# A change to a kernel

A Trainium2 kernel in raw Bass. Each change is traced through the code before it is run; then its result is given, and at the end why.

## The inputs

The reference program's inputs, by name, type and shape:

~~~text
x: float32 [8, 256, 512]
ctx_1024: float32 [8, 256, 256]
fside_BxSx2_0: float32 [8, 256, 2]
g_xattn: float32 [2]
g_ffn: float32 [2]
L0_xattn_Wq: float32 [512, 512]
L0_xattn_Wkv: float32 [256, 1024]
L0_xattn_Wout: float32 [512, 512]
L0_xattn_bout: float32 [512]
L0_ffn_w_gate: float32 [16, 512]
L0_ffn_wg: float32 [16, 512, 352]
L0_ffn_wu: float32 [16, 512, 352]
L0_ffn_wd: float32 [16, 352, 512]
L0_ffn_sg: float32 [512, 704]
L0_ffn_su: float32 [512, 704]
L0_ffn_sd: float32 [704, 512]
L1_xattn_Wq: float32 [512, 512]
L1_xattn_bq: float32 [512]
L1_xattn_Wk: float32 [256, 512]
L1_xattn_bk: float32 [512]
L1_xattn_Wv: float32 [256, 512]
L1_xattn_bv: float32 [512]
L1_xattn_Wkv_dca: float32 [256, 1024]
L1_xattn_bkv_dca: float32 [1024]
L1_xattn_qn_w: float32 [32]
L1_xattn_qn_b: float32 [32]
L1_xattn_kn_w: float32 [32]
L1_xattn_kn_b: float32 [32]
L1_xattn_kn_dca_w: float32 [32]
L1_xattn_kn_dca_b: float32 [32]
L1_xattn_Wo: float32 [512, 512]
L1_xattn_bo: float32 [512]
L1_ffn_gate_w: float32 [8, 512]
L1_ffn_W: float32 [512, 512]
L1_ffn_atoms: float32 [64, 4096]
L1_ffn_expert_atom_weights: float32 [8, 64]
L1_ffn_importance: float32 [8, 4096]
L1_ffn_mask_idx: int32 [4096]
~~~

## The kernel

This version passes the check below. Parts that the changes do not touch are left out, as marked.

~~~python
from contextlib import ExitStack
import numpy as np
import concourse.bass as bass
from concourse import mybir
F32 = mybir.dt.float32
F32R = mybir.dt.float32r
BF16 = mybir.dt.bfloat16
I32 = mybir.dt.int32
U32 = mybir.dt.uint32
ALU = mybir.AluOpType
ACT = mybir.ActivationFunctionType
AX = mybir.AxisListType
P = 128
D = 512
KD = D // P
CD = 256
KC = CD // P
B = 8
S = 256
T = B * S
NT = T // P
BT = S // P
# ... lines 23 to 32 left out
    def __init__(self, filled, freed, items, before=0):
        assert items % len(filled) == 0 and before % len(filled) == 0
        self.before = before // len(filled)
        self.filled, self.freed, self.k, self.per = filled, freed, len(filled), items // len(filled)
# ... lines 37 to 49 left out
    def sem(name):
        taken.append(nc.alloc_semaphore(prefix + name))
        return taken[-1]
    return sem
def r32(ap):
    return ap.bitcast(F32)
# ... lines 56 to 67 left out
        eng.scalar_tensor_tensor(out=y, in0=a, scalar=1.5, in1=y, op0=ALU.add, op1=ALU.mult).then_inc(sem, c.inc())
def layer_norm_scales(eng, sem, c, x, st, w, out, tiles=slice(0, NT)):
# ... lines 70 to 73 left out
def layer_norm_scalars(eng, sem, c, st, w, out, tiles=slice(0, NT)):
# ... lines 75 to 80 left out
    eng.scalar_tensor_tensor(out=w[1], in0=w[1], scalar=0.25, in1=w[1],
                             op0=ALU.mult, op1=ALU.mult).then_inc(sem, c.inc())
    eng.wait_ge(sem, c.now)
    eng.scalar_tensor_tensor(out=w[0], in0=w[0], scalar=1.0 / D, in1=w[1],
                             op0=ALU.mult, op1=ALU.add).then_inc(sem, c.inc())
# ... lines 86 to 90 left out
    eng.scalar_tensor_tensor(out=out[:, :, 1], in0=w[2], scalar=-0.5, in1=w[3],
                             op0=ALU.mult, op1=ALU.mult).then_inc(sem, c.inc())
# ... lines 93 to 97 left out
        sem = semaphores(nc, ctx, "su_")
# ... lines 99 to 117 left out
        sem = semaphores(nc, ctx, name)
# ... lines 119 to 153 left out
def rope_tables(nc, ctx, pos, CS):
    HALF = 4
# ... lines 156 to 160 left out
    sb = lambda name, shape, dt=F32: ctx.enter_context(nc.sbuf_tensor(name, shape, dt))
# ... lines 162 to 165 left out
    sem = semaphores(nc, ctx, "rt_")
# ... lines 167 to 187 left out
        eng.scalar_tensor_tensor(out=A, in0=U, scalar=-HI, in1=A, op0=ALU.mult, op1=ALU.add).then_inc(vdone, c.inc())
        eng.wait_ge(vdone, c.now)
        eng.scalar_tensor_tensor(out=A, in0=U, scalar=-LO, in1=A, op0=ALU.mult, op1=ALU.add).then_inc(vdone, c.inc())
# ... lines 191 to 208 left out
def rope_attention(nc, core, ctx_d, pos, Wq, Wkv, Wout, bout, gate, add_column, columns_added):
    H, HD = 32, 16
    R = 2 * HD
    PAIRS = H // 2
    HALF = PAIRS // 2
    QUADS = H // 4
# ... lines 215 to 218 left out
    NP_, NPT = 4, 10
    NW_ = 3
    VW = 3 * HD
# ... lines 222 to 232 left out
    ROTATED = ("q0", "k0", "q1", "k1")
# ... lines 234 to 237 left out
    def pieces(s):
        found = []
# ... lines 240 to 255 left out
    with ExitStack() as ctx:
        sb = lambda name, shape, dt=F32: ctx.enter_context(nc.sbuf_tensor("a_" + name, shape, dt))
        sem = semaphores(nc, ctx, "a_")
# ... lines 259 to 261 left out
        brow, blow, bias = sb("brow", [1, D]), sb("blow", [1, D], F32R), sb("bias", [2, D], F32R)
# ... lines 263 to 265 left out
        xT, cT = sb("xT", [P, KD, S]), sb("cT", [P, KC, S])
        rot, tmp = sb("rot", [P, 2, D]), sb("tmp", [P, 2, D])
        hlq, hlk = sb("hlq", [P, 2, H, 2, HD]), sb("hlk", [P, 2, H, 2, HD])
        qT, qS, kT = [sb(n, [P, QUADS, S], F32R) for n in ("qT", "qS", "kT")]
        V = [sb(f"V{i}", [P, BT, PAIRS * VW]) for i in range(2)]
        nm = sb("nm", [P, 4, 2, BT])
        den, rec = sb("den", [P, H, BT]), sb("rec", [P, H, BT])
        Pr = sb("P", [P, NP_, BT, S])
        PT = sb("PT", [P, NPT, BT, S])
# ... lines 275 to 277 left out
        SC = [ctx.enter_context(nc.psum_tensor(f"a_SC{i}", [P, 512], F32)) for i in range(2)]
# ... lines 279 to 283 left out
        consts, vseq = sem("consts"), sem("vseq")
        ctx_loaded, xn_ready = sem("ctx_loaded"), sem("xn_ready")
        Wf, We = sem("W_filled"), [sem(f"W_free{i}") for i in range(NW_)]
        parts_done, rotated, hi_done, lo_done = sem("parts_done"), sem("rotated"), sem("hi_done"), sem("lo_done")
        scored = [sem(f"scored{j}") for j in range(2)]
        topped, exp_done = sem("topped"), [sem(f"exp_done{j}") for j in range(2)]
        rec_done, swapped = sem("rec_done"), [sem(f"swapped{i}") for i in range(2)]
        turned, pt_done = [sem(f"turned{j}") for j in range(2)], [sem(f"pt_done{j}") for j in range(2)]
        weighted_done, rec_wide, rec_turned, att_ready = [
            sem(n) for n in ("weighted_done", "rec_wide", "rec_turned", "att_ready")]
# ... lines 294 to 296 left out
        def bank(it):
            return W[number[it] % NW_]
        def filled(eng, it):
            eng.wait_ge(Wf, number[it] + 1)
        def freed(it):
            return We[number[it] % NW_], 1
        def is_freed(eng, it):
            eng.wait_ge(We[number[it] % NW_], number[it] // NW_ + 1)
        def ge(eng, s_, n):
            if n > 0:
                eng.wait_ge(s_, n)
        def until_scored(eng, b, block_):
            for j in range(2):
                ge(eng, scored[j], PAIRS * (b - 1) + HALF * (block_ + 1))
# ... lines 311 to 313 left out
        def unit_target(n):
            t, i = int(n[1]), "ab".index(n[-1])
            dst = qT if n[0] == "q" else kT
# ... lines 317 to 327 left out
        def _(eng):
# ... lines 329 to 333 left out
            def exchange(b, i):
                for t in range(BT):
                    is_freed(eng, (b, f"q{t}" + "ab"[i]))
                quads = slice(QUADS // 2 * i, QUADS // 2 * (i + 1))
                for r in range(0, P, HD):
                    src = r + HD if r % R == 0 else r - HD
                    eng.dma_start(r32(qS[r:r + HD, quads, :]), r32(qT[src:src + HD, quads, :])).then_inc(swapped[i], 16)
# ... lines 341 to 389 left out
        def _(eng):
# ... lines 391 to 417 left out
            def rotate(b, n):
# ... lines 419 to 421 left out
                src = w[:, :].rearrange("p (h a i) -> p h a i", h=H, i=2)
# ... lines 423 to 483 left out
        def _(eng):
# ... lines 485 to 526 left out
            def values(b, n):
                filled(eng, (b, n))
                ge(eng, weighted_done, NO * (b - 1))
                eng.activation(V[b % 2][:, int(n[1]), :].rearrange("p (a c e) -> p a c e", c=3, e=HD)[:, :, 0:3:2, :],
                               bank((b, n))[:, :].rearrange("p (a c e) -> p a c e", c=2, e=HD),
                               ACT.Copy).then_inc(*freed((b, n)))
# ... lines 533 to 554 left out
        def _(eng):
            def free(it):
                ge(eng, We[number[it] % NW_], number[it] // NW_)
            def turn(it, srcs):
                free(it)
                at = 0
                for s_ in srcs:
                    m = eng.transpose(bank(it)[:, at:at + P], s_, core.ident[:, :])
                    at += P
                m.then_inc(Wf, 1)
            def product(it, terms, i, j, with_bias=False):
                if i == 0:
                    free(it)
                last = j == len(terms)
                for k in range(i, j):
                    m = eng.matmul(bank(it)[:, :], terms[k][0], terms[k][1], start=(k == 0),
                                   stop=(k == len(terms) - 1 and not with_bias))
                if last and with_bias:
                    eng.wait_ge(bias_set, 3)
                    eng.wait_ge(bias_in, 16)
                    m = eng.matmul(bank(it)[:, :], ones[:, :], bias[:, :], start=False, stop=True)
                if last:
                    m.then_inc(Wf, 1)
            def item(b, n, i0, i1):
                it = (b, n)
                tok = lambda t: slice(t * P, (t + 1) * P)
# ... lines 581 to 597 left out
                if n[0] in "qk":
                    i, q0 = ROTATED.index(n[0:2]), QUADS // 2 * "ab".index(n[-1])
                    eng.wait_ge(lo_done, 4 * b + i + 1)
# ... lines 601 to 608 left out
            def scores(g):
                b, p = g // PAIRS, g % PAIRS
                if p % HALF == 0:
# ... lines 612 to 614 left out
                    eng.wait_ge(swapped["ab".index(i)], 16 * (P // HD) * (b + 1))
                for j in range(2):
                    ge(eng, exp_done[j], g)
                for t in range(BT):
                    for half, q in enumerate((qT, qS)):
                        for j in range(2):
# ... lines 621 to 623 left out
                            if t == BT - 1 and half == 1:
                                m.then_inc(scored[j], 1)
# ... lines 626 to 634 left out
            def weighted(n):
# ... lines 636 to 654 left out
                m.then_inc(weighted_done, 1)
# ... lines 656 to 672 left out
def expert_ffn(nc, core, w_gate, wg, wu, wd, sg, su, sd, gate, Wq, Wk, Wv, Wkv_dca, Wo):
    E, K, I = wg.shape[0], 4, wg.shape[2]
# ... lines 675 to 701 left out
    def ge(eng, sem, n):
        if n > 0:
            eng.wait_ge(sem, n)
    xn_rows = nc.dram_tensor("b_xn_rows", [T + BLOCK, D], F32, kind="Internal").ap()
    y_rows = nc.dram_tensor("b_y_rows", [T + BLOCK, D], F32, kind="Internal").ap()
    core.xn_rows, core.y_rows = xn_rows, y_rows
    slots = nc.dram_tensor("b_slots", [PADS + BLOCK, 2], F32, kind="Internal").ap()
    with ExitStack() as ctx:
        sb = lambda n, shape, dt=F32: ctx.enter_context(nc.sbuf_tensor("b_" + n, shape, dt))
        sem = semaphores(nc, ctx, "b_")
# ... lines 712 to 744 left out
        R = ctx.enter_context(nc.psum_tensor("b_R", [P, 512], F32))
# ... lines 746 to 756 left out
        consts = sem("consts")
# ... lines 758 to 783 left out
        def _(eng):
            def weights(s, g_, u_, d_):
# ... lines 786 to 790 left out
                eng.dma_start(r[:, GATE + UP:GATE + UP + 2 * D].rearrange("p (j n) -> p j n", j=2),
                              d_[0:2 * P, :].rearrange("(j p) n -> p j n", p=P)).then_inc(raw_in[s % 2], 16)
                eng.dma_start(r[0:TAIL, GATE + UP + 2 * D:RAW], d_[2 * P:I, :]).then_inc(raw_in[s % 2], 16)
# ... lines 794 to 869 left out
        def _(eng):
            for i in range(2):
                eng.memset(raw[i][:, 0:GATE].rearrange("p (k n) -> p k n", k=KD)[:, :, I:GE], 0.0).then_inc(cleared, 1)
                eng.memset(raw[i][:, GATE + UP + 2 * D:RAW], 0.0).then_inc(cleared, 1)
# ... lines 874 to 1029 left out
        def _(eng):
            def split_high(s, i):
# ... lines 1032 to 1036 left out
                eng.activation(wh[s % 2][:, cols], raw[s % 2][:, cols], ACT.Copy).then_inc(w_hi, 1)
            def copy_out(v):
# ... lines 1039 to 1043 left out
                eng.activation(ysb[:, v % RING, :], Y[v % 2][:, :], ACT.Copy).then_inc(y_free, 1)
            def tokens_high(v):
                eng.wait_ge(turned, v + 1)
                ge(eng, up_done, v - 1)
                eng.activation(xh[:, v % 2].rearrange("p k n -> p (k n)"), XT[:, :], ACT.Copy).then_inc(x_hi, 1)
            def acts_high(v):
                eng.wait_ge(a_turned, v + 1)
                ge(eng, y_done, v - 1)
                eng.activation(ah[:, v % 2, :], AT[:, 0:J * P], ACT.Copy).then_inc(a_hi, 1)
# ... lines 1053 to 1060 left out
            eng.activation(raw[0][:, 0:GATE].rearrange("p (k n) -> p k n", k=KD)[:, :, I:GE],
                           R[:, 0:KD * E].rearrange("p (k n) -> p k n", k=KD), ACT.Copy).then_inc(gw_ready, 1)
# ... lines 1063 to 1066 left out
            for u in range(-2, NU + 1):
# ... lines 1068 to 1086 left out
                if u == 22:
                    eng.wait_ge(plan_turned, 1)
                    eng.activation(plan_i[:, :, :].rearrange("o a n -> o (a n)"), R[0:1, 0:128],
                                   ACT.Copy).then_inc(plan_known, 1)
        @block.vector
        def _(eng):
# ... lines 1093 to 1107 left out
            def tokens_low(v):
                eng.wait_ge(x_hi, v + 1)
                ge(eng, up_done, v - 1)
                eng.tensor_tensor(xl[:, v % 2].rearrange("p k n -> p (k n)"), XT[:, :],
                                  r32(xh[:, v % 2]).rearrange("p k n -> p (k n)"), ALU.subtract).then_inc(x_lo, 1)
            def acts_low(v):
                eng.wait_ge(a_hi, v + 1)
                ge(eng, y_done, v - 1)
                eng.tensor_tensor(al[:, v % 2, :], AT[:, 0:J * P], r32(ah[:, v % 2, :]), ALU.subtract).then_inc(a_lo, 1)
# ... lines 1117 to 1217 left out
            def centre_next(i):
# ... lines 1219 to 1229 left out
                eng.tensor_scalar(next_mean[:, :], next_mean[:, :], float(h) / D, None, ALU.mult).then_inc(vseq, c.inc())
# ... lines 1231 to 1277 left out
def normed_attention(nc, core, weights, ctx_d, bq, bk, bv, bkv_dca, qn_w, qn_b, kn_w, kn_b,
                     kn_dca_w, kn_dca_b, bo_d, gate):
    H, HD = 16, 32
    DCA = 16
    MAIN = S - DCA
    MT = MAIN - P
    R = 64
    PAIRS = H // 2
    HALF = PAIRS // 2
    LEAD = 2
    QH = 4
    NQ = H // QH
    NP_, NPT = 6, 6
    NW_ = 3
    SCALE = 1.0 / HD ** 0.5
    END = B * PAIRS
    ITEMS_AT = {-17: ("C", "X0", "X1"), -16: ("Q0",), -15: ("Q1",), -14: ("K1",), -13: ("K0",),
# ... lines 1295 to 1300 stand in the diff
    NORMED = ("q0", "q1", "k1", "k0")
    SQUARED_AT = {-15: 0, -14: 1, -13: 2, -12: 3}
    SUMMED_AT = {-14: 0, -13: 1, -12: 2, -11: 3}
    SCALED_AT = {-11: 0, -10: 1, -9: 2, -8: 3}
    HIGH_AT = {-10: 0, -9: 1, -8: 2, -7: 3}
    LOW_AT = {-9: 0, -8: 1, -7: 2, -6: 3}
    def items(s):
        found = []
        for b in range(B):
# ... lines 1310 to 1315 stand in the diff
    number = {}
    for s_ in range(FIRST, LAST):
        for it_ in items(s_):
            number[it_] = len(number)
    with ExitStack() as ctx:
        sb = lambda name, shape, dt=F32: ctx.enter_context(nc.sbuf_tensor("c_" + name, shape, dt))
        sem = semaphores(nc, ctx, "c_")
        wq, wo = weights[:, 0:4, :], weights[:, 12:16, :]
# ... lines 1324 to 1342 stand in the diff
        Pr = sb("P", [P, NP_, BT, S])
# ... lines 1344 to 1349 stand in the diff
        SC = [ctx.enter_context(nc.psum_tensor(f"c_SC{i}", [P, 512], F32)) for i in range(2)]
        T = [ctx.enter_context(nc.psum_tensor(f"c_T{i}", [P, 512], F32)) for i in range(2)]
        O = ctx.enter_context(nc.psum_tensor("c_O", [P, 512], F32))
        cleared, rows_in, ln_in = [sem(n) for n in ("cleared", "rows_in", "ln_in")]
        x_first, x_second, x_rest, bias_set = [sem(n) for n in ("x_first", "x_second", "x_rest", "bias_set")]
        consts, vseq = sem("consts"), sem("vseq")
        first_scales, all_scales = [sem(n) for n in ("first_scales", "all_scales")]
        ctx_loaded, xn_ready = sem("ctx_loaded"), sem("xn_ready")
        Wf, We = sem("W_filled"), [sem(f"W_free{i}") for i in range(NW_)]
# ... lines 1359 to 1365 stand in the diff
        turned, pt_done = [sem(f"turned{j}") for j in range(2)], [sem(f"pt_done{j}") for j in range(2)]
        weighted_done, rec_wide, rec_turned, att_ready = [
            sem(n) for n in ("weighted_done", "rec_wide", "rec_turned", "att_ready")]
        block = ctx.enter_context(nc.Block())
        X = core.Xa
        def bank(it):
            return W[number[it] % NW_]
        def filled(eng, it):
            eng.wait_ge(Wf, number[it] + 1)
        def freed(it):
            return We[number[it] % NW_], 1
        def is_freed(eng, it):
            eng.wait_ge(We[number[it] % NW_], number[it] // NW_ + 1)
        def ge(eng, s_, n):
            if n > 0:
                eng.wait_ge(s_, n)
        def until_scored(eng, b, block_):
# ... lines 1383 to 1391 stand in the diff
            return v.rearrange("p (h e) -> p h e", e=HD)
        def by_scalar(n):
            return n[1] == "0"
        NLN = 8
        @block.sync
        def _(eng):
            def context(b):
                if b:
                    filled(eng, (b - 1, "C"))
                for t in range(BT):
# ... lines 1402 to 1416 stand in the diff
                eng.dma_start(brow[r:r + 2, kind, :], src.partition_broadcast(2)).then_inc(rows_in, 16)
            for half, b_ in enumerate((bk, bv)):
                v = b_.rearrange("(h s e) -> s h e", s=2, e=HD)
                cols = slice(half * D // 2, (half + 1) * D // 2)
                for s in range(2):
                    eng.dma_start(brow[0:2, 1 + s, cols].rearrange("p (h e) -> p h e", e=HD),
                                  v[s].partition_broadcast(2)).then_inc(rows_in, 16)
            eng.dma_start(X[:, BT:2 * BT, :], kept(1)).then_inc(x_second, 16)
            for b in range(2, B):
                eng.dma_start(X[:, BT * b:BT * (b + 1), :], kept(b)).then_inc(x_rest, 16)
            for c, (a, b_) in enumerate(((qn_w, qn_b), (kn_w, kn_b))):
                for i, v in enumerate((a, b_)):
                    eng.dma_start(lnc[:, c, i, :], v.partition_broadcast(P)).then_inc(ln_in, 16)
            for i, (v, d) in enumerate(((kn_w, kn_dca_w), (kn_b, kn_dca_b))):
                eng.dma_start(lnc[0:MT, 2, i, :], v.partition_broadcast(MT)).then_inc(ln_in, 16)
                eng.dma_start(lnc[MT:P, 2, i, :], d.partition_broadcast(DCA)).then_inc(ln_in, 16)
            for s in range(FIRST, LAST):
                for b in range(B):
# ... lines 1435 to 1451 stand in the diff
                if b:
                    filled(eng, (b - 1, "X1"))
                    eng.wait_ge(all_scales, min(b, 2))
                else:
                    eng.wait_ge(first_scales, 1)
                for t in range(BT):
                    i = BT * b + t
                    eng.tensor_scalar(xn[:, t, :], X[:, i, :], lnsc[:, i, 0:1], lnsc[:, i, 1:2],
# ... lines 1460 to 1465 stand in the diff
                x = cen[:, n, :].rearrange("p (h e) -> p h e", e=HD)
                case = (0, 0, 2, 1)[n]
                eng.wait_ge(spread, b + 1)
# ... lines 1469 to 1504 left out
        def _(eng):
# ... lines 1506 to 1515 left out
            def scales(first, last):
                eng.wait_ge(vseq, c.now)
                layer_norm_scales(eng, vseq, c, X, st, llw, lnsc, slice(first, last))
# ... lines 1519 to 1523 left out
            eng.scalar_tensor_tensor(out=low_row[:, :], in0=one(1), scalar=-1.0, in1=one(3),
                                     op0=ALU.mult, op1=ALU.subtract).then_inc(vseq, c.inc())
            eng.tensor_tensor(second_row[:, :], one(2), one(3), ALU.add).then_inc(vseq, c.inc())
# ... lines 1527 to 1541 stand in the diff
            eng.wait_ge(x_second, 16)
            scales(BT, 2 * BT)
            eng.sem_inc(all_scales, 1)
            def top(g, j):
                eng.wait_ge(scored[j], g + 1)
                v = SC[j][:, :].rearrange("p (t k) -> p t k", t=BT)
                eng.tensor_reduce(nm[:, g % 4, j, :, 0], v[:, :, 0:MAIN], AX.X, ALU.max, negate=True)
                eng.tensor_reduce(nm[:, g % 4, j, :, 1], v[:, :, MAIN:S], AX.X, ALU.max,
# ... lines 1550 to 1553 left out
                eng.tensor_tensor(Pr[:, (2 * g + j) % NP_, :, MAIN:S], v[:, :, MAIN:S],
                                  nm[:, g % 4, j, :, 1].unsqueeze(2).to_broadcast([P, BT, DCA]), ALU.add).then_inc(shifted, 1)
            def denominators(g):
# ... lines 1557 to 1559 left out
                eng.tensor_reduce(den[:, h:h + 2, :, 1], Pr[:, i:i + 2, :, MAIN:S], AX.X, ALU.add).then_inc(vseq, c.inc())
                eng.wait_ge(vseq, c.now)
                eng.reciprocal(rec[:, h:h + 2, :, :], den[:, h:h + 2, :, :]).then_inc(rec_done, 1)
            def turned_back(g):
                eng.wait_ge(turned[0], g + 1)
                ge(eng, weighted_done, (g - NPT // 2) // 2 + 1)
                eng.tensor_copy(PT[:, 2 * g % NPT, :, :].rearrange("p t s -> p (t s)"), T[0][:, :]).then_inc(pt_done[0], 1)
            def squares_summed(b, n):
# ... lines 1568 to 1570 left out
                eng.tensor_reduce(ss[:, n * H:(n + 1) * H], sq[:, n % 2, :].rearrange("p (h e) -> p h e", h=H),
# ... lines 1572 to 1578 left out
                eng.wait_ge(vseq, c.now)
                eng.sem_inc(spread, 1)
            def low_part(b, n):
                eng.wait_ge(hi_done, 4 * b + n + 1)
# ... lines 1583 to 1589 stand in the diff
                b, q = n // NQ, n % NQ
                eng.wait_ge(rec_turned, n + 1)
                if b >= 2:
                    filled(eng, (b - 2, "O1"))
                eng.tensor_tensor(aT[b % 2][:, q, :], O[:, 0:S], recT[:, n % 2, :], ALU.mult).then_inc(att_ready, 1)
            def add_out(b, t):
                xx = X[:, BT * b + t, :]
                filled(eng, (b, f"O{t}"))
                eng.scalar_tensor_tensor(out=xx, in0=bank((b, f"O{t}"))[:, :], scalar=gate, in1=xx,
                                         op0=ALU.mult, op1=ALU.add).then_inc(*freed((b, f"O{t}")))
            def out_stats(b, t):
                is_freed(eng, (b, f"O{t}"))
                eng.bn_stats(core.st[:, BT * b + t, :], X[:, BT * b + t, :])
            for s in range(FIRST, LAST):
# ... lines 1604 to 1620 left out
                if s in STATS_AT:
                    eng.wait_ge(x_rest, 16 * (B - 2))
# ... lines 1623 to 1641 left out
        def _(eng):
            def exponentials(g, j):
# ... lines 1644 to 1648 left out
                for t in range(BT):
                    e = eng.activation(Pr[:, i, t, 0:MAIN], SC[j][:, t * S:t * S + MAIN], ACT.Exp,
                                       bias=nm[:, g % 4, j, t, 0:1], accum_out=den[:, h, t, 0:1])
                if j == 0:
                    e.then_inc(exp_done[0], 1)
                else:
                    v = Pr[:, i - 1:i + 1, :, MAIN:S]
                    eng.activation(v, v, ACT.Exp).then_inc(exp_done[1], 1)
            def turned_back(g):
                eng.wait_ge(turned[1], g + 1)
                ge(eng, weighted_done, (g - NPT // 2) // 2 + 1)
                eng.activation(PT[:, (2 * g + 1) % NPT, :, :].rearrange("p t s -> p (t s)"), T[1][:, :],
                               ACT.Copy).then_inc(pt_done[1], 1)
            def turned_denominators(n):
                eng.wait_ge(weighted_done, n + 1)
                ge(eng, att_ready, n - 1)
                eng.activation(recT[:, n % 2, :], O[:, S:2 * S], ACT.Copy).then_inc(rec_turned, 1)
# ... lines 1666 to 1677 stand in the diff
                if b:
                    filled(eng, (b - 1, "Q1"))
                eng.activation(xT[:, :, t * P:(t + 1) * P], bank((b, n))[:, :].rearrange("p (k n) -> p k n", k=KD),
                               ACT.Copy).then_inc(*freed((b, n)))
            def deviations(b, n):
# ... lines 1683 to 1689 stand in the diff
                eng.wait_ge(scaled, 4 * b + n + 1)
                if b:
                    w = NORMED[n]
                    filled(eng, (b - 1, w + "b"))
# ... lines 1694 to 1707 stand in the diff
                if 0 <= s + 1 < END:
                    exponentials(s + 1, 0)
                    exponentials(s + 1, 1)
                if s % 2 == 0 and 4 <= s <= END + 2:
                    turned_denominators((s - 4) // 2)
                for b, n in items(s):
                    if n[0] in "qk" and by_scalar(n):
# ... lines 1715 to 1720 stand in the diff
                        deviations(b, n)
                    if n[0] == "V":
                        values(b, n)
                for b, n in due(s, HIGH_AT):
                    high_part(b, n)
        @block.tensor
        def _(eng):
            def free(it):
                ge(eng, We[number[it] % NW_], number[it] // NW_)
            def turn(it, srcs):
                free(it)
                at = 0
                for s_ in srcs:
                    m = eng.transpose(bank(it)[:, at:at + P], s_, core.ident[:, :])
                    at += P
                m.then_inc(Wf, 1)
            def product(it, terms, tile, kind):
                free(it)
                n = 0
                for lhs, rhs in terms:
                    eng.matmul(bank(it)[:, :], lhs, rhs, start=(n == 0), stop=False)
                    n += 1
                eng.wait_ge(bias_set, 3)
                eng.matmul(bank(it)[:, :], flags[:, tile, :], bias[:, kind, :], start=False, stop=True).then_inc(Wf, 1)
            def side(k, i):
                return wkv[:, k, :].rearrange("p (h s e) -> p s h e", s=2, e=HD)[:, i]
            def item(b, n):
                it = (b, n)
                tok = lambda t: slice(t * P, (t + 1) * P)
                if n == "C":
                    eng.wait_ge(ctx_loaded, (b + 1) * 32)
                    turn(it, [ctxb[:, t, tok(k)] for t in range(BT) for k in range(KC)])
                if n[0] == "X":
                    t = int(n[1])
                    eng.wait_ge(xn_ready, BT * b + t + 1)
                    turn(it, [xn[:, t, tok(k)] for k in range(KD)])
                if n[0] == "Q":
# ... lines 1758 to 1770 stand in the diff
                    turn(it, [hlq[:, i, 2 * p:2 * p + 2, :, :].rearrange("p h s e -> p (h s e)")
                              for p in range(p0, p0 + HALF)])
                if n[0] == "k":
                    i, p0 = NORMED.index(n[0:2]), HALF * "ab".index(n[-1])
                    eng.wait_ge(lo_done, 4 * b + i + 1)
                    turn(it, [hlk[:, i - 2, 2 * p:2 * p + 2, :, :].rearrange("p h s e -> p (h s e)")
                              for p in range(p0, p0 + HALF)])
                if n[0] == "O":
                    t = int(n[1])
                    eng.wait_ge(att_ready, NQ * (b + 1))
                    product(it, [(aT[b % 2][:, k, tok(t)], wo[:, k, :]) for k in range(KD)], 0, 3)
# ... lines 1782 to 1801 stand in the diff
                    ge(eng, pt_done[j], g)
                    for k in range(BT):
                        for t in range(BT):
                            m = eng.transpose(T[j][:, k * S + t * P:k * S + (t + 1) * P],
                                              Pr[:, (2 * g + j) % NP_, t, k * P:(k + 1) * P], core.ident[:, :])
                    m.then_inc(turned[j], 1)
            def weighted(n):
                b, q = n // NQ, n % NQ
                o = O
# ... lines 1811 to 1816 stand in the diff
                    eng.wait_ge(pt_done[j], 2 * n + 2)
                for t in range(BT):
                    eng.transpose(o[:, S + t * P:S + (t + 1) * P],
                                  recw[:, n % 2, t, :, :].rearrange("p h e -> p (h e)"), core.ident[:, :])
                for k in range(BT):
                    for j in range(QH):
                        h = QH * q + j
                        m = eng.matmul(o[HD * j:HD * (j + 1), 0:S], V[b % 2][:, k, h * HD:(h + 1) * HD],
                                       PT[:, (QH * n + j) % NPT, k, :], start=(k == 0), stop=(k == BT - 1))
                m.then_inc(weighted_done, 1)
# ... lines 1827 to 1838 left out
    eng.indirect_dma_start(out=table, out_offset=bass.IndirectOffsetOnAxis(ap=core.place_rows[:, c:c + 1], axis=0),
                           in_=core.place_sums[:, c, :], in_offset=None, compute_op=ALU.add).then_inc(scattered, 16)
def scatter_tables(nc, core, x, W, atoms, eaw, importance, mask_idx, table):
    E, A = eaw.shape
    NS = mask_idx.shape[0]
    C = NS // P
    H = D
    NP = 3
    NW = 512
    with ExitStack() as ctx:
        sb = lambda n, shape, dt=F32: ctx.enter_context(nc.sbuf_tensor("st_" + n, shape, dt))
        sem = semaphores(nc, ctx, "st_")
# ... lines 1851 to 1870 left out
        HALF = C // 2
# ... lines 1872 to 1877 left out
        consts, vseq, aseq, eq_ready, eqm_ready, parts_ready, tb_done, delta_done, delta_used, wT_done, summed = [
            sem(n) for n in ("consts", "vseq", "aseq", "eq_ready", "eqm_ready", "parts_ready", "tb_done", "delta_done",
                             "delta_used", "wT_done", "summed")]
# ... lines 1881 to 1903 left out
        def _(eng):
            eng.memset(zeros[:, :], 0.0).then_inc(consts, 1)
            eng.memset(ones[:, :], 1.0).then_inc(consts, 1)
            eng.iota(dump_i[:, :], pattern=[[1, C]], base=H * H, channel_multiplier=C).then_inc(consts, 1)
            for i in range(2):
                half = slice(i * HALF, (i + 1) * HALF)
                eng.wait_ge(eq_ready, i + 1)
                eng.affine_select(out=eqm[:, half, :], in_=eq[:, half, :], compare_op=ALU.is_gt, fill=0.0, base=0,
                                  pattern=[[0, HALF], [1, P]], channel_multiplier=-1).then_inc(eqm_ready, 1)
        @block.scalar
        def _(eng):
            def widen(k):
                eng.wait_ge(w_turned, k + 1)
                eng.activation(wide[:, k], wb[k % 3][:, :].unsqueeze(2).to_broadcast([P, H, E]), ACT.Copy).then_inc(wide_ready, 1)
            eng.wait_ge(vseq, 1)
            eng.activation(ea[:, :], ea[:, :], ACT.Exp, bias=m1[:, 0:1], accum_out=s1[:, 0:1]).then_inc(aseq, 1)
            eng.wait_ge(tb_done, 1)
            eng.activation(eaT[:, :], tb[:, :], ACT.Copy).then_inc(aseq, 1)
# ... lines 1922 to 1927 left out
        def _(eng):
# ... lines 1929 to 1936 left out
            rows = row_i[:, :].rearrange("p (q c) -> p c q", c=C)
            for i in range(2):
                half = slice(i * HALF, (i + 1) * HALF)
# ... lines 1940 to 2018 left out
def routed_maps(nc, core, gate_w, table, out):
    E, K = gate_w.shape[0], 2
# ... lines 2021 to 2029 left out
    C = 3
    CONSTS = 8
    assert NR <= 64 and PADS == P * BLOCK and SPARE <= 8
    def ge(eng, sem, n):
        if n > 0:
            eng.wait_ge(sem, n)
    xn_rows = core.xn_rows
    y_rows = nc.dram_tensor("d_y_rows", [K * T + PADS + SPARE * BLOCK, D], F32, kind="Internal").ap()
    slots = nc.dram_tensor("d_slots", [PADS + SPARE * BLOCK, C], F32, kind="Internal").ap()
    with ExitStack() as ctx:
        sb = lambda n, shape, dt=F32: ctx.enter_context(nc.sbuf_tensor("d_" + n, shape, dt))
        sem = semaphores(nc, ctx, "d_")
# ... lines 2042 to 2051 left out
        before, s8 = sb("before", [P, NG, E], BF16), sb("s8", [P, E])
# ... lines 2053 to 2071 left out
        R = ctx.enter_context(nc.psum_tensor("d_R", [P, 512], F32))
# ... lines 2073 to 2078 left out
        empty_set, slots_cleared, consts, vseq = [sem(n) for n in ("empty_set", "slots_cleared", "consts", "vseq")]
        xn_ready, turned, copied, lg_done, lg_copied, lg_turned = [
            sem(n) for n in ("xn_ready", "turned", "copied", "lg_done", "lg_copied", "lg_turned")]
# ... lines 2082 to 2093 left out
        def map_rows(eng, k):
            eng.dma_start(M[:, k % 2].rearrange("p r e -> p (r e)"),
                          table[k * P * D:(k + 1) * P * D, :].rearrange("(p r) e -> p (r e)", p=P)).then_inc(m_in[k], 16)
# ... lines 2097 to 2099 left out
        def _(eng):
# ... lines 2101 to 2127 left out
            for q in range(NG):
                for k in range(K):
                    rows = y_rows[k * T + q * GT * P:k * T + (q + 1) * GT * P, :]
                    eng.dma_start(choice(k, q), rows.rearrange("(t p) d -> p t d", p=P)).then_inc(parts_in[q], 16)
# ... lines 2132 to 2191 left out
        def _(eng):
# ... lines 2193 to 2198 left out
            def logits(g):
                eng.wait_ge(gw_ready, 1)
                eng.wait_ge(copied, GT * (g + 1))
# ... lines 2202 to 2274 left out
        def _(eng):
            def tokens_copied(t):
# ... lines 2277 to 2279 left out
                eng.activation(xT[:, g % 2, :, t % GT * P:(t % GT + 1) * P],
                               XT[t % 2][:, :].rearrange("p (k n) -> p k n", k=KD), ACT.Copy).then_inc(copied, 1)
            def logits_copied(g):
                eng.wait_ge(lg_done, g + 1)
                ge(eng, lg_turned, g - 1)
                eng.activation(lgT[:, g % 2, :], LGT[:, :], ACT.Copy).then_inc(lg_copied, 1)
# ... lines 2286 to 2288 left out
            def experts_first(k):
                eng.wait_ge(m_in[k], 16)
                eng.activation(Me[:, 0:E // 2, k, :], M[:, k % 2, :, 0:E // 2].rearrange("p r e -> p e r"),
                               ACT.Copy).then_inc(m_first, 1)
            def rows_copied_(r):
                eng.wait_ge(rows_turned, r + 1)
                ge(eng, y_done, r - 1)
                eng.activation(xT[:, r % 2, :, 0:P], XT[r % 2][:, :].rearrange("p (k n) -> p k n", k=KD),
                               ACT.Copy).then_inc(rows_copied, 1)
            eng.wait_ge(gw_turned, 1)
            eng.activation(gwT[:, :, :].rearrange("p k e -> p (k e)"), R[:, 0:KD * E], ACT.Copy).then_inc(gw_ready, 1)
# ... lines 2300 to 2310 left out
            eng.activation(plan_i[:, :, :].rearrange("o a n -> o (a n)"), R[0:1, 0:128], ACT.Copy).then_inc(plan_known, 1)
# ... lines 2312 to 2316 left out
        def _(eng):
# ... lines 2318 to 2344 left out
            def weights(g):
# ... lines 2346 to 2466 left out
    core = Core()
    table = nc.dram_tensor("table", [D * D + mask_idx.shape[0], atom_weights.shape[0]], F32, kind="Internal").ap()
    with ExitStack() as ctx:
        core.X = ctx.enter_context(nc.sbuf_tensor("X", [P, NT, D], F32))
        core.ident = ctx.enter_context(nc.sbuf_tensor("ident", [P, P], F32))
        core.gates = ctx.enter_context(nc.sbuf_tensor("gates", [P, 4], F32))
        core.st = ctx.enter_context(nc.sbuf_tensor("st", [P, NT, 6], F32))
# ... lines 2474 to 2485 left out
        core.Xa = ctx.enter_context(nc.sbuf_tensor("Xa", [P, NT, D], F32))
# ... lines 2487 to 2507 left out
~~~

## The check

Each version is built for the chip and then run in the instruction-level simulator with its race detector on. The run must end, and the outputs must be finite and agree with the reference within bounds. A version can fail by a data race, a semaphore race, a deadlock, NaN or inf, wrong values, a read of memory that it has not written, or a refusal by the build. The simulator fills memory that was never written with NaN and refuses most reads of bytes that still belong to an earlier tile.

## Change 1, to the kernel above

~~~diff
--- before.py
+++ after.py
@@ -1295,6 +1295,9 @@
                 -6: ("q0a", "q1a"), -5: ("k1a",), -4: ("k0a", "V1"), -2: ("q0b", "q1b"),
                 -1: ("k1b", "V0"), 0: ("k0b",), 13: ("O0",), 14: ("O1",)}
     LAST_AT = {11: ("O0",), 12: ("O1",)}
+    DCA_AT = {-17: ("D",), -16: ("E",), -15: ("F",)}
+    DCA_TILE = 2
+    COPIES = {"q": 4, "k": 8}
     FIRST, LAST = -20, END + 5
     TOKENS, SPREAD = -20, -11
     STATS_AT, SCALES = {-11: 4, -10: 8, -9: 12}, -8
@@ -1310,6 +1313,7 @@
             at = s - PAIRS * b
             named = ITEMS_AT.get(at, ()) if b < B - 1 or at < PAIRS else LAST_AT.get(at, ())
             found += [(b, n) for n in named]
+        found += [(0, n) for n in DCA_AT.get(s, ())]
         return [i for i in found if i[1][0] in "qk"] + [i for i in found if i[1][0] not in "qk"]
     def due(s, table):
         return [(b, table[s - PAIRS * b]) for b in range(B) if s - PAIRS * b in table]
@@ -1324,19 +1328,21 @@
         wkv, wdc = [weights[:, i:i + 4, :].rearrange("p (k s) d -> p k (s d)", k=KC) for i in (4, 8)]
         lnsc, st, llw = sb("lnsc", [P, NT, 2]), sb("st", [P, NT, 6]), sb("llw", [P, 5, NT])
         mean = sb("mean", [4, 2 * H])
-        bias = sb("bias", [4, 4, D], F32R)
-        main_row = sb("main_row", [4, BT, P])
-        flags = sb("flags", [4, BT, P], F32R)
+        bias = sb("bias", [P, 4, D], F32R)
+        main_row = sb("main_row", [4, BT + 1, P])
+        flags = sb("flags", [P, BT + 1, P], F32R)
         low_row, second_row, sign = [sb(n, [4, 1]) for n in ("low_row", "second_row", "sign")]
         lnc = sb("lnc", [P, 3, 2, HD])
         ctxb = sb("ctx", [P, BT, CD])
         xn = sb("xn", [P, BT, D])
         xT = sb("xT", [P, KD, S])
-        cT, cD = [sb(f"cT{i}", [P, KC, S]) for i in range(2)], [sb(f"cD{i}", [P, KC, P]) for i in range(2)]
+        cT = [sb(f"cT{i}", [P, KC, S]) for i in range(2)]
         cen, sq = sb("cen", [P, 4, D]), sb("sq", [P, 2, D])
         ss, lw = sb("ss", [P, 4 * H]), sb("lw", [P, 3, 4 * H])
         hlq, hlk = sb("hlq", [P, 2, H, 2, HD]), sb("hlk", [P, 2, H, 2, HD])
-        qT, qS, kT = [sb(n, [P, PAIRS, S], F32R) for n in ("qT", "qS", "kT")]
+        qT, kT = [sb(n, [P, HALF, S], F32R) for n in ("qT", "kT")]
+        q4, k4 = [sb(n, [P, 2, PAIRS, S], F32R) for n in ("q4", "k4")]
+        dca = weights[:, 8:10, :]
         V = [sb(f"V{i}", [P, BT, D]) for i in range(2)]
         nm = sb("nm", [P, 4, 2, BT, 2])
         den, rec, ratio = sb("den", [P, H, BT, 2]), sb("rec", [P, H, BT, 2]), sb("ratio", [P, 2, 2, BT])
@@ -1344,6 +1350,7 @@
         PT = sb("PT", [P, NPT, BT, S])
         brow = PT[0:4, 0:4, :, :].rearrange("p k t s -> p k (t s)")
         bhigh = Pr[0:4, 0:4, :, :].rearrange("p k t s -> p k (t s)")
+        dctx, dcT = PT[:, 4, 0, 0:CD], PT[:, 5, 0, 0:KC * P].rearrange("p (k n) -> p k n", k=KC)
         recw, recT = sb("recw", [P, 2, BT, QH, HD]), sb("recT", [P, 2, S])
         aT = [sb(f"aT{i}", [P, NQ, S]) for i in range(2)]
         W = [ctx.enter_context(nc.psum_tensor(f"c_W{i}", [P, 512], F32)) for i in range(NW_)]
@@ -1359,7 +1366,8 @@
         cen_done, sq_done, ss_done, spread, scaled = [
             sem(n) for n in ("cen_done", "sq_done", "ss_done", "spread", "scaled")]
         pseq, hi_done, lo_done = sem("pseq"), sem("hi_done"), sem("lo_done")
-        swapped = [sem(f"swapped{i}") for i in range(2)]
+        copied = {n: sem(f"copied_{n}") for n in "qk"}
+        dctx_in, dca_k_in, dca_v_in = [sem(n) for n in ("dctx_in", "dca_k_in", "dca_v_in")]
         scored = [sem(f"scored{j}") for j in range(2)]
         topped, shifted, exp_done = sem("topped"), sem("shifted"), [sem(f"exp_done{j}") for j in range(2)]
         rec_done, p_ready = sem("rec_done"), sem("p_ready")
@@ -1383,9 +1391,13 @@
             for j in range(2):
                 ge(eng, scored[j], PAIRS * (b - 1) + HALF * (block_ + 1))
         def unit_target(n):
-            t, i = int(n[1]), "ab".index(n[-1])
+            t = int(n[1])
             dst = qT if n[0] == "q" else kT
-            return dst[:, HALF * i:HALF * (i + 1), t * P:(t + 1) * P]
+            return dst[:, :, t * P:(t + 1) * P]
+        def halves(b, i):
+            return 2 * b + i
+        def until_copied(eng, n, k):
+            ge(eng, copied[n[0]], 16 * COPIES[n[0]] * k)
         def part(n, i):
             return (hlq[:, n] if n < 2 else hlk[:, n - 2])[:, :, i, :]
         def as_part(v):
@@ -1402,15 +1414,33 @@
                     eng.dma_start(ctxb[:, t, :], ctx_d[b, t * P:(t + 1) * P, :]).then_inc(ctx_loaded, 16)
             def kept(b):
                 return core.y_rows[b * S:(b + 1) * S, :].rearrange("(t p) d -> p t d", p=P)
-            def exchange(b, i):
+            def spread_out(b, n, i):
                 for t in range(BT):
-                    is_freed(eng, (b, f"q{t}" + "ab"[i]))
+                    is_freed(eng, (b, f"{n}{t}" + "ab"[i]))
+                until_scored(eng, b, i)
                 pairs = slice(HALF * i, HALF * (i + 1))
-                for r in range(0, P, HD):
-                    src = r + HD if r % R == 0 else r - HD
-                    eng.dma_start(r32(qS[r:r + HD, pairs, :]), r32(qT[src:src + HD, pairs, :])).then_inc(swapped[i], 16)
+                for j in range(2):
+                    if n == "q":
+                        for r in (0, R):
+                            eng.dma_start(r32(q4[r:r + R, j, pairs, :]),
+                                          r32(qT[R * j:R * (j + 1), :, :])).then_inc(copied["q"], 16)
+                    else:
+                        for r in range(0, P, HD):
+                            src = R * j + (HD if r >= R else 0)
+                            eng.dma_start(r32(k4[r:r + HD, j, pairs, :]),
+                                          r32(kT[src:src + HD, :, :])).then_inc(copied["k"], 16)
+            def dca_keys(b):
+                ge(eng, lo_done, 4 * (b - 1) + 3)
+                is_freed(eng, (0, "E"))
+                eng.dma_start(cen[MT:P, 2, :], dca[DCA * b:DCA * (b + 1), 0, :]).then_inc(dca_k_in, 16)
+            def dca_values(b):
+                ge(eng, weighted_done, NQ * (b - 1))
+                is_freed(eng, (0, "F"))
+                eng.dma_start(V[b % 2][MT:P, 1, :], dca[DCA * b:DCA * (b + 1), 1, :]).then_inc(dca_v_in, 16)
             eng.dma_start(X[:, 0:BT, :], kept(0)).then_inc(x_first, 16)
             context(0)
+            for b in range(B):
+                eng.dma_start(dctx[DCA * b:DCA * (b + 1), :], ctx_d[b, MAIN:S, :]).then_inc(dctx_in, 16)
             eng.wait_ge(cleared, 1)
             pieces = [(0, bq, 0), (0, bo_d, 3), (2, bkv_dca[0:D], 1), (2, bkv_dca[D:2 * D], 2)]
             for r, src, kind in pieces:
@@ -1435,17 +1465,21 @@
                     if b and s - PAIRS * b == TOKENS:
                         context(b)
                 for b, n in items(s):
-                    if n[0:2] == "q1":
-                        exchange(b, "ab".index(n[-1]))
+                    if n == "K1":
+                        dca_keys(b)
+                    if n == "V1":
+                        dca_values(b)
+                    if n[0:2] in ("q1", "k0"):
+                        spread_out(b, n[0], "ab".index(n[-1]))
         @block.gpsimd
         def _(eng):
             c = Count()
             eng.memset(brow, 0.0).then_inc(cleared, 1)
-            for i in range(2):
-                eng.memset(cT[i][:, :, :], 0.0).then_inc(consts, 1)
-                eng.memset(cD[i][:, :, :], 0.0).then_inc(consts, 1)
-            eng.memset(main_row[:, :, :], 1.0).then_inc(consts, 1)
-            eng.wait_ge(consts, 5)
+            eng.memset(main_row[:, 0:BT, :], 1.0).then_inc(consts, 1)
+            eng.memset(main_row[:, DCA_TILE, :], 0.0).then_inc(consts, 1)
+            eng.memset(r32(flags[:, :, :]), 0.0).then_inc(consts, 1)
+            eng.memset(r32(bias[:, :, :]), 0.0).then_inc(consts, 1)
+            eng.wait_ge(consts, 4)
             eng.affine_select(out=main_row[:, 1, :], in_=main_row[:, 1, :], compare_op=ALU.is_ge, fill=0.0,
                               base=MT - 1, pattern=[[-1, P]], channel_multiplier=0).then_inc(consts, 1)
             def tokens(b):
@@ -1460,6 +1494,8 @@
                                       ALU.mult, ALU.add).then_inc(xn_ready, 1)
             def squares(b, n):
                 eng.wait_ge(cen_done, 4 * b + n + 1)
+                if NORMED[n] == "k1":
+                    eng.wait_ge(dca_k_in, 16 * (b + 1))
                 ge(eng, ss_done, 4 * b + n - 1)
                 eng.tensor_tensor(sq[:, n % 2, :], cen[:, n, :], cen[:, n, :], ALU.mult).then_inc(sq_done, 1)
             def norm(b, n):
@@ -1527,15 +1563,15 @@
             eng.wait_ge(vseq, c.now)
             eng.tensor_scalar(sign[:, :], second_row[:, :], -2.0, 1.0, ALU.mult, ALU.add).then_inc(vseq, c.inc())
             eng.wait_ge(vseq, c.now)
-            eng.wait_ge(consts, 6)
-            eng.tensor_scalar(flags[:, :, :], main_row[:, :, :], sign[:, 0:1], second_row[:, 0:1],
+            eng.wait_ge(consts, 5)
+            eng.tensor_scalar(flags[0:4, :, :], main_row[:, :, :], sign[:, 0:1], second_row[:, 0:1],
                               ALU.mult, ALU.add).then_inc(bias_set, 1)
             eng.wait_ge(rows_in, 8 * 16)
             centred(brow[:, 0:2, :].rearrange("p k (h e) -> p k h e", e=HD), 2, H, 4)
             eng.wait_ge(vseq, c.now)
             eng.tensor_copy(bhigh.bitcast(F32R), brow).then_inc(bias_set, 1)
             eng.wait_ge(bias_set, 2)
-            eng.scalar_tensor_tensor(out=bias[:, :, :], in0=bhigh, scalar=low_row[:, 0:1], in1=brow,
+            eng.scalar_tensor_tensor(out=bias[0:4, :, :], in0=bhigh, scalar=low_row[:, 0:1], in1=brow,
                                      op0=ALU.mult, op1=ALU.add).then_inc(bias_set, 1)
             eng.wait_ge(ln_in, NLN * 16)
             eng.tensor_scalar(lnc[:, 0, :, :], lnc[:, 0, :, :], SCALE, None, ALU.mult).then_inc(vseq, c.inc())
@@ -1583,7 +1619,7 @@
                 eng.tensor_tensor(part(n, 1), as_part(cen[:, n, :]), part(n, 0), ALU.subtract).then_inc(lo_done, 1)
             def unit(b, n):
                 filled(eng, (b, n))
-                until_scored(eng, b, "ab".index(n[-1]))
+                until_copied(eng, n, halves(b, "ab".index(n[-1])))
                 eng.tensor_copy(unit_target(n), bank((b, n))[:, :].rearrange("p (g n) -> p g n", g=HALF)
                                 ).then_inc(*freed((b, n)))
             def normalise(n):
@@ -1666,12 +1702,17 @@
             def turned_context(b):
                 filled(eng, (b, "C"))
                 if b >= 2:
-                    filled(eng, (b - 2, "V1"))
-                w = bank((b, "C"))[:, :].rearrange("p (t k n) -> p t k n", t=BT, k=KC)
-                c_, d_ = cT[b % 2], cD[b % 2]
-                eng.activation(c_[:, :, 0:P], w[:, 0], ACT.Copy)
-                eng.activation(c_[:, :, P:MAIN], w[:, 1, :, 0:MT], ACT.Copy)
-                eng.activation(d_[:, :, MT:P], w[:, 1, :, MT:P], ACT.Copy).then_inc(*freed((b, "C")))
+                    filled(eng, (b - 2, "V0"))
+                eng.activation(cT[b % 2][:, :, :].rearrange("p k (t n) -> p t k n", t=BT),
+                               bank((b, "C"))[:, :].rearrange("p (t k n) -> p t k n", t=BT, k=KC),
+                               ACT.Copy).then_inc(*freed((b, "C")))
+            def dca_rows(n):
+                filled(eng, (0, n))
+                if n == "D":
+                    eng.activation(dcT, bank((0, n))[:, 0:KC * P].rearrange("p (k n) -> p k n", k=KC),
+                                   ACT.Copy).then_inc(*freed((0, n)))
+                else:
+                    eng.activation(dca[:, "EF".index(n), :], bank((0, n))[:, :], ACT.Copy).then_inc(*freed((0, n)))
             def turned_tokens_(b, n):
                 t = int(n[1])
                 filled(eng, (b, n))
@@ -1683,7 +1724,8 @@
                 i = NORMED.index(n[0].lower() + n[1])
                 filled(eng, (b, n))
                 ge(eng, lo_done, 4 * (b - 1) + i + 1)
-                eng.activation(cen[:, i, :], bank((b, n))[:, :], ACT.Copy).then_inc(cen_done, 1)
+                rows = MT if n == "K1" else P
+                eng.activation(cen[0:rows, i, :], bank((b, n))[0:rows, :], ACT.Copy).then_inc(cen_done, 1)
                 eng.wait_ge(cen_done, 4 * b + i + 1)
                 eng.sem_inc(We[number[b, n] % NW_], 1)
             def high_part(b, n):
@@ -1694,14 +1736,15 @@
                 eng.activation(part(n, 0).bitcast(F32R), as_part(cen[:, n, :]), ACT.Copy).then_inc(hi_done, 1)
             def unit(b, n):
                 filled(eng, (b, n))
-                until_scored(eng, b, "ab".index(n[-1]))
+                until_copied(eng, n, halves(b, "ab".index(n[-1])))
                 eng.activation(unit_target(n), bank((b, n))[:, :].rearrange("p (g n) -> p g n", g=HALF),
                                ACT.Copy).then_inc(*freed((b, n)))
             def values(b, n):
                 filled(eng, (b, n))
                 ge(eng, weighted_done, NQ * (b - 1))
-                eng.activation(V[b % 2][:, int(n[1]), :], bank((b, n))[:, :], ACT.Copy).then_inc(*freed((b, n)))
-            eng.wait_ge(consts, 6)
+                rows = MT if n == "V1" else P
+                eng.activation(V[b % 2][0:rows, int(n[1]), :], bank((b, n))[0:rows, :],
+                               ACT.Copy).then_inc(*freed((b, n)))
             for s in range(FIRST, LAST):
                 if 0 <= s - 1 < END:
                     turned_back(s - 1)
@@ -1715,6 +1758,8 @@
                         unit(b, n)
                     if n == "C":
                         turned_context(b)
+                    if n[0] in "DEF":
+                        dca_rows(n)
                     if n[0] == "X":
                         turned_tokens_(b, n)
                     if n[0] in "QK":
@@ -1758,13 +1803,17 @@
                     t = int(n[1])
                     is_freed(eng, (b, f"X{t}"))
                     product(it, [(xT[:, k, tok(t)], wq[:, k, :]) for k in range(KD)], 0, 0)
+                if n == "D":
+                    eng.wait_ge(dctx_in, 16 * B)
+                    turn(it, [dctx[:, tok(k)] for k in range(KC)])
+                if n[0] in "EF":
+                    i = "EF".index(n)
+                    is_freed(eng, (0, "D"))
+                    product(it, [(dcT[:, k, :], wdc[:, k, i * D:(i + 1) * D]) for k in range(KC)], DCA_TILE, 1 + i)
                 if n[0] in "KV":
                     t, i = int(n[1]), "KV".index(n[0])
                     is_freed(eng, (b, "C"))
-                    terms = [(cT[b % 2][:, k, tok(t)], side(k, i)) for k in range(KC)]
-                    if t:
-                        terms += [(cD[b % 2][:, k, :], wdc[:, k, i * D:(i + 1) * D]) for k in range(KC)]
-                    product(it, terms, t, 1 + i)
+                    product(it, [(cT[b % 2][:, k, tok(t)], side(k, i)) for k in range(KC)], t, 1 + i)
                 if n[0] == "q":
                     i, p0 = NORMED.index(n[0:2]), HALF * "ab".index(n[-1])
                     eng.wait_ge(lo_done, 4 * b + i + 1)
@@ -1782,20 +1831,15 @@
             def scores(g):
                 b, p = g // PAIRS, g % PAIRS
                 if p % HALF == 0:
-                    i = "ab"[p // HALF]
-                    for n in ("q0" + i, "q1" + i, "k1" + i, "k0" + i):
-                        is_freed(eng, (b, n))
-                    eng.wait_ge(swapped["ab".index(i)], 16 * (P // HD) * (b + 1))
+                    for n in "qk":
+                        until_copied(eng, n, halves(b, p // HALF) + 1)
                 for j in range(2):
                     ge(eng, exp_done[j], g)
-                for t in range(BT):
-                    for half, q in enumerate((qT, qS)):
-                        for j in range(2):
-                            rows = slice(R * j, R * (j + 1))
-                            m = eng.matmul(SC[j][:, t * S:(t + 1) * S], q[rows, p, t * P:(t + 1) * P], kT[rows, p, :],
-                                           start=(half == 0), stop=(half == 1))
-                            if t == BT - 1 and half == 1:
-                                m.then_inc(scored[j], 1)
+                for j in range(2):
+                    for t in range(BT):
+                        m = eng.matmul(SC[j][:, t * S:(t + 1) * S], q4[:, j, p, t * P:(t + 1) * P], k4[:, j, p, :],
+                                       start=True, stop=True)
+                    m.then_inc(scored[j], 1)
             def turn_exponentials(g):
                 eng.wait_ge(p_ready, g + 1)
                 for j in (1, 0):
@@ -1811,6 +1855,7 @@
                 if q == 0:
                     is_freed(eng, (b, "V0"))
                     is_freed(eng, (b, "V1"))
+                    eng.wait_ge(dca_v_in, 16 * (b + 1))
                 ge(eng, att_ready, n)
                 eng.wait_ge(rec_wide, n + 1)
                 for j in range(2):
~~~

### Trace

1. Hunks in order.
- Constants: `DCA_AT` adds items D, E, F at s = -17, -16, -15; `DCA_TILE = 2`; `COPIES` q 4, k 8.
- `items`: appends `(0, n)` after the batch items, so bank numbers shift.
- Buffers: `bias` and `flags` go to P partitions, `main_row` and `flags` to three tiles. `cD` and `qS` go, `qT`/`kT` halve, `q4`/`k4` appear, and `dca` is a view of `weights[:, 8:10, :]`.
- `dctx`, `dcT` are views of PT slots 4 and 5.
- Semaphores: `swapped` leaves; `copied` q/k, `dctx_in`, `dca_k_in`, `dca_v_in` arrive.
- Helpers: `unit_target` without a half index; `halves`, `until_copied`.
- Sync: `spread_out`, `dca_keys`, `dca_values`, eight `dctx` loads.
- GpSimd: memsets and `consts` counts; `squares` waits `dca_k_in`.
- Vector: `consts` 5, `[0:4]` slices, new wait in `unit`.
- Scalar: whole `turned_context`, `dca_rows`, `rows = MT`, `consts` wait removed.
- Tensor: D/E/F products, one-matmul `scores`, `dca_v_in` wait.

2. Do the `consts` counts still close? Four memsets give 4, GpSimd waits 4, `affine_select` gives 5, and Vector waits 5 before writing `flags[0:4]` and `bias[0:4]`. Partitions 4 to 127 are zeroed by the `r32(...)` memsets. Tensor waits `bias_set` 3, raised by Vector after `consts` 5, so the zero rows are ordered too. The removed Scalar wait guarded the zeroed `cT` and `cD`; `cT` is now fully written by its own copy.

3. Are the bias flags right for tile 2? `main_row` is 0 there, so flags = `second_row`. Its rows 2 and 3 carry `bkv_dca`, as `pieces` places it. Tiles 0 and 1 keep their old values.

4. Bank numbering: C 0, X0 1, X1 2, D 3, Q0 4, E 5, Q1 6, F 7, K1 8. E uses bank 2, and `is_freed(0,"E")` wants `We[2] >= 2`: X1, then E. D is freed by Scalar at s = -17, before E and F read `dcT`. Each of D, E, F fills once and frees once, so later numbers stay consistent. One-letter names reach `n[1]` only behind a test of `n[0]` in the printed loops. The vector and tensor loop bodies are left out.

5. `dca` overwrites weights still in use? `wdc` k = 0 is slots 8 and 9, k = 1 is slots 10 and 11. E reads 8 and 10; F reads 9 and 11. E's copy writes slot 8 after `filled(E)`, F's writes slot 9 after `filled(F)`. F's reads miss slot 8. No later printed product names `wdc`, since K and V now use only `side`.

6. PT overlap: `brow` takes slots 0 to 3. `dctx` (slot 4) is read by D's transposes after `dctx_in >= 128`, from eight loads into 16 partitions each. Slot 4 is next written by Vector `turned_back(2)`, after `turned[0] >= 3`. Tensor raises that after D, and the Trainium skill's TensorE page has matmuls complete in program order. Slot 5 is written by Scalar and read by E and F; its next writer waits `turned[1] >= 3`, also after F.

7. `cen[112:128, 2]`: `NORMED[2]` is k1. Scalar writes rows 0:112, the DMA rows 112:128, disjoint. The DMA for b waits `lo_done >= 4(b-1)+3`, which is the low part of k1 in b-1, the last printed reader. `squares` waits `16(b+1)`; `scaled`, the high part and the low part follow it. Because `lo_done` of b-1 depends on that wait, only one such load is in flight. Unselected rows of K1 in PSUM are never copied.

8. Can two `dca_v_in` loads be in flight, so that `dca_v_in >= 16` is met by a mixture? For b = 1 the guard `ge(weighted_done, 0)` is empty. But at s = 4 `items` puts `k0a` before `V1`, and `spread_out(1,"k",0)` waits `is_freed(1,"k0a")`. Scalar frees `k0a` only after `turned_back(3)`, which waits `weighted_done >= (3-3)//2+1 = 1`. Weighted 0 had itself waited `dca_v_in >= 16`. So load 0 has landed. For general b, `turned_back(8b-5)` waits `4b-3 = 4(b-1)+1`, the first weighted of batch b-1. The last, b = 7, waits 25. That semaphore suspicion closes.

9. V rows: the DMA for b >= 2 waits `weighted_done >= 4(b-1)`, so batch b-2's readers of that buffer are done. Reads wait `dca_v_in` at q == 0 and follow in order.

10. `copied`: per half q adds 2 x 2 = 4 DMAs, k adds 2 x 4 = 8, matching `COPIES`. Each next half's DMAs wait for both units, and both units wait `until_copied(2b+i)`, all earlier halves. So increments of two halves never mix on one semaphore. First trip waits 0; middle (b=3,a) wants 64*6 for q; last (7,b) 64*15. `scores` wants one half more.

11. Overwriting `q4`/`k4` half i of b waits `until_scored`: 8(b-1)+4(i+1), the last reader of that half in b-1. For b = 1, i = 0 that is 4. The single-half `qT`/`kT` is protected by step 10.

12. Is the mathematics right? Transposed rows per head are hi 32, lo 32. `q4[:, j]` becomes hi, lo, hi, lo. For `k4`, src is 64j at r = 0 and 32, and 64j+32 at r = 64 and 96: hi, hi, lo, lo. The 128-row dot gives all four products, as the two matmuls did. Shapes [64,4,256] and [32,4,256] agree. Two closed groups share a bank, so the second `start` harms nothing.

13. Could sync block a cycle? `k0b` of b at s = 8b waits scores through g = 8b-1, which need only batch b-1's copies. Scores from 8b+4 need the copy of `k0b`, whose units wait only on filled banks and half a. `dca_keys` at s = 8b-14 waits a low part at 8b-15. The exact tensor loop order is left out; the printed waits point backwards.

14. `turned_context` waits V0 of b-2 at s = 8b-17; `items` lists V0 ahead of C, so the bank is filled first.

15. Space in bytes: small tensors and `lnc` 13004 with bias, flags and `main_row`; `ctx`, `xn`, `xT`, `cT` 14336; `cen`, `sq`, `ss`, `lw` 13312; `hlq`, `hlk` 16384; `qT`, `kT` 8192; `q4`, `k4` 32768; V 8192; `nm` to `ratio` 672; Pr, PT 24576; `recw`, `recT`, `aT` 12288. Sum 143724, which is 15360 more than before. With Xa and one 32768-byte weights tensor, ident, gates and `st`: 210172 against about 212,800. Other live tensors, and whether weights shares `core.X`, are left out, so the total cannot be finished; this is the leading risk.

16. Weighing: no ordering or value fault is found in the printed lines. The riskiest new access is the V load for b = 1, closed by `turned_back`'s `ge(eng, weighted_done, (g - NPT // 2) // 2 + 1)` behind `is_freed` of `k0a`. A space refusal is possible but not shown. The forecast is a pass.

Verdict before the run: it passes the check (chance of passing: 77 in 100).

### Result

The version passed the check. It also gave the right result on a Trainium2 chip.

## Why change 1 passed

A near version failed with a data race:

~~~text
RaceCondition: Single-core race (core 0)
WRITE(c_sq) without proper synchronization with prior op READ(c_sq) which is PE instruction #8431, but this WRITE is only synchronized with PE instructions through #8430.
Prior Instruction I-28060 :  PE Matmult wait:S[c_W_free2]>=1 out=[dt.float32@c_W2_set:[[512, 128], [1, 512]]] in=[dt.float32@X_set+4096:[[8192, 128], [1, 512]], dt.float32@c_sq_set:[[1024, 128], [1, 128]]] start_tensor_calc=True stop_tensor_calc=False tile_size=(128, 128) tile_position=(0, 0) 
[cut]
~~~

From that version to this one:

~~~diff
--- before.py
+++ after.py
@@ -1343,5 +1343,4 @@
         qT, kT = [sb(n, [P, HALF, S], F32R) for n in ("qT", "kT")]
         q4, k4 = [sb(n, [P, 2, PAIRS, S], F32R) for n in ("q4", "k4")]
-        dctx, dcT = cen[:, 3, 0:CD], sq[:, 0, 0:KC * P].rearrange("p (k n) -> p k n", k=KC)
         dca = weights[:, 8:10, :]
         V = [sb(f"V{i}", [P, BT, D]) for i in range(2)]
@@ -1352,4 +1351,5 @@
         brow = PT[0:4, 0:4, :, :].rearrange("p k t s -> p k (t s)")
         bhigh = Pr[0:4, 0:4, :, :].rearrange("p k t s -> p k (t s)")
+        dctx, dcT = PT[:, 4, 0, 0:CD], PT[:, 5, 0, 0:KC * P].rearrange("p (k n) -> p k n", k=KC)
         recw, recT = sb("recw", [P, 2, BT, QH, HD]), sb("recT", [P, 2, S])
         aT = [sb(f"aT{i}", [P, NQ, S]) for i in range(2)]
~~~

The easiest place to break was the borrowed home of `dcT`, which Tensor reads in E and F while the pipeline for batch 0 is already running. The line that keeps it right is `dctx, dcT = PT[:, 4, 0, 0:CD], PT[:, 5, 0, 0:KC * P]...`. PT slot 5 is next written by Scalar's `turned_back(2)`, behind `eng.wait_ge(turned[1], g + 1)`, that is 3. Tensor raises that after E and F, and the Trainium skill's TensorE page has matmuls complete in program order.

The near version had `dcT` in `sq[:, 0]`. Its message names a PE read of `c_sq` with `X_set+4096` as the other operand, output `c_W2` and wait `c_W_free2>=1`. That is E's first product: number 5, bank 2, weight slot 8. The write is likely GpSimd's `squares(0, 0)`; the message does not name it. That write waits `cen_done >= 1`, which Scalar raises after `filled` of Q0, number 4. Nothing made it wait for E, number 5, which fits "only synchronized with PE instructions through #8430".

The rule comes from the message and the code: a borrowed buffer's next writer, when it is a compute instruction on another engine than the borrower's last read, must wait for an increment made after that read. The near version on a chip: not run.

The trace in hindsight. The forecast was right. Step 6 decided it: it followed `dcT` in slot 5 to its next writer and closed that on `turned[1] >= 3`, the ordering the near version lacked in `sq`. Step 16 ranked the V load as riskiest, whereas the near failure was in the `dcT` buffer. Recounted: E's bank 2 and free count 2, the `weighted_done` wait 4b-3 with 25 at the end, copies 64*6 and 64*15, and the sums 143724 and 210172.

Step 15 rested on left-out lines; the message's `X_set+4096` puts the weights inside X, and the pass settles space for the build. Step 13 left the Tensor loop order open; the pass shows no deadlock. Step 4 covered printed loops only.

To carry over. When a change parks one-time data in a buffer that a pipeline later reuses, find the buffer's next writer and check that its wait is raised after the last borrowed read, not merely after an earlier item on the same engine.
